# A change to a kernel

A Trainium2 kernel in raw Bass. Each change is traced through the code before it is run; then its result is given, and at the end why.

## The inputs

From the reference program:

~~~python
kernel_name = 'mk_metaformer_d2_conv_nhwc256_r4_c0e1d2'
~~~

The reference program's inputs, by name, type and shape:

~~~text
x: float32 [32, 16, 16, 64]
L0_conv_w1: float32 [3, 3, 64, 64]
L0_conv_b1: float32 [64]
L0_conv_w2: float32 [3, 3, 64, 64]
L0_conv_b2: float32 [64]
L0_ffn_router_w: float32 [8, 64]
L0_ffn_w1: float32 [8, 64, 64]
L0_ffn_b1: float32 [8, 64]
L0_ffn_w2: float32 [8, 64, 64]
L0_ffn_b2: float32 [8, 64]
L1_conv_Wd: float32 [8, 64, 64]
L1_conv_Wc: float32 [64, 512]
L1_conv_bc: float32 [64]
L1_ffn_Wr: float32 [64, 8]
L1_ffn_br: float32 [8]
L1_ffn_W1: float32 [8, 64, 64]
L1_ffn_b1: float32 [8, 64]
L1_ffn_g1: float32 [8, 64]
L1_ffn_be1: float32 [8, 64]
L1_ffn_m1: float32 [8, 64]
L1_ffn_v1: float32 [8, 64]
L1_ffn_W2: float32 [8, 64, 64]
L1_ffn_b2: float32 [8, 64]
L1_ffn_g2: float32 [8, 64]
L1_ffn_be2: float32 [8, 64]
L1_ffn_m2: float32 [8, 64]
L1_ffn_v2: float32 [8, 64]
L1_ffn_Wo: float32 [8, 64, 64]
L1_ffn_bo: float32 [8, 64]
~~~

## The kernel

This version passes the check below. Parts that the changes do not touch are left out, as marked.

~~~python
from contextlib import ExitStack
import concourse.bass as bass
from concourse import mybir
ALU = mybir.AluOpType
ACT = mybir.ActivationFunctionType
AX = mybir.AxisListType
F32 = mybir.dt.float32
F32R = mybir.dt.float32r
P = 128
B, H, W, C = 32, 16, 16, 64
E = 8
T = 4
NP = B // 2
KP = E // 2
CH = P * T
NB = NP // 2
T2 = 2 * T
# ... lines 18 to 21 left out
LAG = 4
NM = NB + LAG
# ... lines 24 to 26 left out
VECS = ["L0_ffn_b1", "L1_ffn_b1", "L1_ffn_g1", "L1_ffn_be1", "L1_ffn_m1", "L1_ffn_v1",
# ... lines 28 to 34 left out
def wait(eng, sem, value):
    if isinstance(value, int) and value <= 0:
        return
    eng.wait_ge(sem, value)
def rep(ap, axis, n):
    shape = list(ap.shape)
    shape[axis] = n
    return ap.broadcast_to(shape)
def metaformer_kernel(nc, a, out):
    ctx = ExitStack()
    with ctx:
        def sb(name, shape, dt=F32):
            return ctx.enter_context(nc.sbuf_tensor(name, shape, dt))
        sems = {}
# ... lines 49 to 59 stand in the diff
        two_ident = sb("two_ident", [P, C])
        half_mean = sb("half_mean", [P, P])
        sel_f = sb("sel_f", [P, KP, P])
        sel = sb("sel", [P, KP, P], F32R)
# ... lines 64 to 72 left out
        w1f = sb("w1f", [P, E * C])
        w1s = sb("w1s", [P, 2, E * C], F32R)
# ... lines 75 to 79 left out
        wdT = sb("wdT", [C, 8, 2, C])
# ... lines 81 to 95 stand in the diff
        veps = sb("veps", [P, 16])
# ... lines 97 to 107 left out
        YZ = sb("YZ", [P, NP, 2, C])
# ... lines 109 to 122 left out
        cs = sb("cs", [P, T2 * P], F32R)
# ... lines 124 to 129 stand in the diff
        one2 = sb("one2", [P, T2, E])
# ... lines 131 to 136 left out
        xcn = Zd[:, 0:NP // 2, :].rearrange("p i (u c) -> p (i u) c", c=C)
        xnc = YZ[:, :, :, :].rearrange("p (v i) t c -> p v (i t) c", v=2)
        hlc = xn[:, :, :].bitcast(F32R).rearrange("p (v i) (t s c) -> p v (i t) s c", v=2, t=2, s=2)
        fsum = sb("fsum", [P, T2, C])
        feat = Td[:, 8:10, :].rearrange("p i (u c) -> p (i u) c", u=2)
        featT = Td[0:C, 0:4, :].rearrange("p i n -> p (i n)")
        fl = sb("fl", [P, 4, T, E])
# ... lines 144 to 150 stand in the diff
        S = sem
        x_in = [S(f"x_in{g}") for g in range(NG)]
        x_first = [S(f"x_first{half}") for half in range(2)]
# ... lines 154 to 159 stand in the diff
        conv_wT, conv_wTs, conv_v, conv_vs = S("conv_wT"), S("conv_wTs"), S("conv_v"), S("conv_vs")
# ... lines 161 to 233 left out
        mix_centred = S("mix_centred")
# ... lines 235 to 241 stand in the diff
        conv_copied = S("conv_copied")
        mix_back_done = S("mix_back_done")
        mix_added = S("mix_added")
        ffn_T = S("ffn_T")
        ffn_T_copied = S("ffn_T_copied")
        batch_sum = S("batch_sum")
        rt_tensor = S("rt_tensor")
        rt_logits = S("rt_logits")
        rt_vector = S("rt_vector")
        rt_scalar = S("rt_scalar")
        rt_exp_table = S("rt_exp_table")
        rt_spread = S("rt_spread")
        rt_copied_vector = S("rt_copied_vector")
        rt_copied_scalar = S("rt_copied_scalar")
        const_added = S("const_added")
        layer1_done = S("layer1_done")
        layer1_relu = S("layer1_relu")
        layer2_done = S("layer2_done")
        layer2_scaled = S("layer2_scaled")
        layer3_done = S("layer3_done")
        ffn_y_copied = S("ffn_y_copied")
        ffn_y_back = S("ffn_y_back")
        ffn_added = S("ffn_added")
        stored = S("stored")
        x_dram = a["x"].rearrange("b h w c -> (b h w c)").rearrange("(i p n) -> p i n", p=P, n=T * C)
        o_dram = out.rearrange("b h w c -> (b h w c)").rearrange("(i p n) -> p i n", p=P, n=T * C)
        def blk(t, b):
            return t[:, bass.ds(2 * b, 2), :].rearrange("p i (t c) -> p (i t) c", c=C)
        def slots(g):
            return slice(0 if g < NB else T2, T2 if g < LAG else 2 * T2)
# ... lines 272 to 282 left out
        def halves(j):
            return slice(C * j, C * (j + 1))
# ... lines 285 to 288 left out
        def _(sp):
            for half in range(2):
                first = slice(GP // 2 * half, GP // 2 * (half + 1))
                sp.dma_start(x[:, first, :], x_dram[:, first, :]).then_inc(x_first[half], 16)
            for g in range(1, NG):
# ... lines 294 to 300 stand in the diff
            for half in range(2):
                s = slice(C * half, C * (half + 1))
                sp.dma_start(vec_rows[ROW_GB1:ROW_GB1 + 1, s], a["L0_conv_b1"].rearrange("(a c) -> a c", a=1)).then_inc(w_vec, 16)
                sp.dma_start(vec_rows[ROW_GB2:ROW_GB2 + 1, s], a["L0_conv_b2"].rearrange("(a c) -> a c", a=1)).then_inc(w_vec, 16)
                sp.dma_start(vec_rows[ROW_ROUTER:NROWS, s], a["L0_ffn_router_w"]).then_inc(w_vec, 16)
            sp.dma_start(vec_rows[ROW_BC:ROW_BC + 1, 0:C], a["L1_conv_bc"].rearrange("(a c) -> a c", a=1)).then_inc(w_vec, 16)
            for half in range(2):
                s = slice(C * half, C * (half + 1))
                sp.dma_start(w1f[s, :].rearrange("p (e h) -> p e h", e=E), a["L0_ffn_w1"].rearrange("e c h -> c e h")).then_inc(w_moe, 16)
                sp.dma_start(b2rows[E * half:E * (half + 1), :], a["L0_ffn_b2"]).then_inc(w_moe, 16)
                sp.dma_start(w2[s, :, :], a["L0_ffn_w2"].rearrange("(k two) h c -> two h k c", two=2)[half]).then_inc(w_moe, 16)
                sp.dma_start(wd[s, :, :], a["L1_conv_Wd"].rearrange("(k two) c e -> two c k e", two=2)[half]).then_inc(w_conv, 16)
            sp.dma_start(wc[:, :, :], a["L1_conv_Wc"].rearrange("o (d e) -> o d e", d=8)).then_inc(w_conv, 16)
# ... lines 314 to 331 stand in the diff
            g.memset(neg_half[:, :], -0.5).then_inc(consts, 1)
            g.memset(pos_half[:, :], 0.5).then_inc(consts, 1)
            g.memset(eps_vec[:, 0:T2], EPS_C).then_inc(consts, 1)
# ... lines 335 to 341 stand in the diff
            g.memset(half_mean[:, :], 0.0).then_inc(consts, 1)
# ... lines 343 to 354 left out
            fill(ident[:, :], 1.0, 0, [[-1, P]]).then_inc(consts, 1)
# ... lines 356 to 361 left out
            for base in (0, -E):
# ... lines 363 to 369 stand in the diff
                g.tensor_scalar(veps[:, :], mv2[:, gr % 2, :, 1], EPS_C, None, ALU.add).then_inc(tok_var_eps, 1)
# ... lines 371 to 402 left out
            for i, (n, bn) in enumerate((("1", bn1), ("2", bn2))):
                pool.wait_ge(bn_pow, i + 1)
                k = 2 + 4 * i
                g.tensor_tensor(bn[:, 0, :], bn_t[:, 2 * i + 1, :], col("L1_ffn_g" + n), ALU.mult).then_inc(bn_step, 1)
                g.tensor_tensor(bn_t[:, 2 * i, :], col("L1_ffn_b" + n), col("L1_ffn_m" + n), ALU.subtract).then_inc(bn_step, 1)
                pool.wait_ge(bn_step, k + 2)
                g.tensor_tensor(bn_t[:, 2 * i + 1, :], bn_t[:, 2 * i, :], bn[:, 0, :], ALU.mult).then_inc(bn_step, 1)
                pool.wait_ge(bn_step, k + 3)
                g.tensor_tensor(bn[:, 1, :], bn_t[:, 2 * i + 1, :], col("L1_ffn_be" + n), ALU.add).then_inc(bn_step, 1)
# ... lines 412 to 419 stand in the diff
# ... lines 420 to 422 left out
                gx = blk(xn, b).rearrange("p (i t) c -> p i t c", t=T)
                gb = rep(gate[:, 2 * b:2 * b + 2, :].rearrange("p i (o c) -> p i o c", o=1), 2, T)
                g.tensor_tensor(gx, gx, gb, ALU.mult).then_inc(gated, 1)
                pool.wait_ge(gated, b)
                g.tensor_tensor(blk(x, b), blk(x, b), blk(xn, b), ALU.add).then_inc(x1_ready, 1)
# ... lines 428 to 473 left out
            def mix_rstd(g_):
                sl = slots(g_)
# ... lines 476 to 479 left out
                g.tensor_tensor(veps[:, sl], mv[:, sl, 1], eps_vec[:, sl], ALU.add).then_inc(mix_var_eps, 1)
                pool.wait_ge(mix_var_eps, g_ + 1)
# ... lines 482 to 488 stand in the diff
# ... lines 489 to 491 left out
# ... lines 492 to 498 stand in the diff
                    pool.wait_ge(mix_normed, g_)
                    g.tensor_tensor(fsum[:, :, :], fsum[:, :, :], xnc[:, (g_ - 1) % 2, T2:2 * T2], ALU.add).then_inc(batch_sum, 1)
            pool.wait_ge(rt_vector, R_CTAB)
            ct = rep(ctab[:, :].rearrange("p (o n) -> p o n", o=1), 1, 2)
            with g.Fori(0, NB) as b:
                g.tensor_tensor(x[:, bass.ds(2 * b, 2), :], x[:, bass.ds(2 * b, 2), :], ct, ALU.add).then_inc(const_added, 1)
        @block.vector
        def _(dve):
            v = nc.vector
            def over(col, n, c=C):
                return rep(col.rearrange("p (n o) -> p n o", o=1), 2, c)
# ... lines 510 to 679 left out
            def mix_stat(g_, part):
                b, s0 = (g_ - LAG, T2) if part else (g_, 0)
# ... lines 682 to 686 left out
                if part:
                    dve.wait_ge(mix_added, 2 * b + 2)
# ... lines 689 to 695 stand in the diff
# ... lines 696 to 707 left out
            def mix_sub(g_):
# ... lines 709 to 722 stand in the diff
                i = 2 * b + q
                dve.wait_ge(mix_back_done, i + 1)
                v.tensor_tensor(x[:, i, :], x[:, i, :], bank[4 + q][:, 0:T * C], ALU.add).then_inc(mix_added, 1)
# ... lines 726 to 813 left out
            for half in range(2):
                flat = b2sel[halves(half), :, :, :].rearrange("p k s e -> p (k s e)")
                step = 2 * E + 2
# ... lines 817 to 822 stand in the diff
            v.tensor_tensor(gx, gx, gb, ALU.mult).then_inc(first_x1, 1)
            dve.wait_ge(first_x1, 1)
            v.tensor_tensor(blk(x, 0), blk(x, 0), blk(xn, 0), ALU.add).then_inc(first_x1, 1)
# ... lines 826 to 829 left out
# ... lines 830 to 836 stand in the diff
# ... lines 837 to 898 left out
            for b in range(NM - 2):
# ... lines 900 to 904 left out
                if b + 3 < NM:
                    mix_aggr(b + 3)
# ... lines 907 to 917 stand in the diff
            rstep(R_FEATT, v.tensor_copy(featT[:, :], bank[1][0:C, :]))
            dve.wait_ge(rt_logits, 1)
            brb = rep(br[:, :].rearrange("p (o e) -> p o e", o=1), 1, T)
            rstep(R_LOG, v.tensor_tensor(fl[:, 0], bank[0][:, 0:T * E].rearrange("p (t e) -> p t e", t=T), brb, ALU.add))
            dve.wait_ge(rt_vector, R_LOG)
            rstep(R_MAX, v.tensor_reduce(fm[:, 0, :], fl[:, 0], AX.X, ALU.max))
            dve.wait_ge(rt_vector, R_MAX)
# ... lines 925 to 927 left out
            dve.wait_ge(rt_vector, R_SUM)
            rstep(R_REC, v.reciprocal(fm[:, 2, :], fm[:, 1, :]))
            dve.wait_ge(rt_vector, R_REC)
            rstep(R_W, v.tensor_tensor(fl[:, 3], fl[:, 2], over(fm[:, 2, :], T, E), ALU.mult))
            dve.wait_ge(rt_vector, R_W)
# ... lines 933 to 973 stand in the diff
            def z_diagonals(gr):
                act_e.wait_ge(Z0_ready, gr + 1)
                act_e.wait_ge(diag_zero, 1)
                for j in range(2):
                    last = s.activation(on_diag(Zd, gr, j), YZ[halves(j), GP * gr:GP * (gr + 1), 1, :], ACT.Copy)
# ... lines 979 to 1031 left out
            act_e.wait_ge(cols_ready, 1)
# ... lines 1033 to 1040 stand in the diff
            act_e.wait_ge(conv_wT, 1)
            s.activation(wdT[:, :, 0, :], bank[6][0:C, :].rearrange("p (d c) -> p d c", d=8), ACT.Copy).then_inc(conv_wTs, 1)
            ns_copy(7)
            gate_relu(0)
            s.activation(wdT[:, :, 1, :], bank[6][0:C, :].rearrange("p (d c) -> p d c", d=8), ACT.Copy).then_inc(conv_wTs, 1)
            gate_tanh(0)
            ns_copy(8)
            s.activation(wcT[:, :, :].rearrange("p d c -> p (d c)"), bank[7][0:C, :], ACT.Copy).then_inc(conv_wTs, 1)
# ... lines 1049 to 1063 left out
            def evac_c(b, q):
# ... lines 1065 to 1067 left out
                s.activation(cs[:, CH * q:CH * (q + 1)], bank[6 + q][:, :], ACT.Copy).then_inc(weights_T_copied, 1)
            def evac_y(b, q):
                act_e.wait_ge(second_done, KP * (2 * b + q + 1))
                wait(act_e, moe_y_back, 2 * b + q - 1)
                s.activation(yTs[:, q, :], bank[4 + q][:, 0:2 * P], ACT.Copy).then_inc(moe_y_copied, 1)
            def gelu(b, n):
                N = 8 * b + n
                act_e.wait_ge(hidden_done, N + 1)
# ... lines 1076 to 1087 stand in the diff
                act_e.wait_ge(mix_T, i + 1)
                wait(act_e, conv_done, i - 1)
                src = bank[6 + q][:, :].rearrange("p (t i r w) -> p i r w t", t=T, i=2, r=H)
                for j in range(2):
                    dst = xp[:, 2 * q + j, 1:H + 1, 1:W + 1].rearrange("p r (w t) -> p r w t", t=T)
                    last = s.activation(dst, src[:, j], ACT.Copy)
                last.then_inc(mix_padded, 1)
            def mix_bias(b, q):
                i = 2 * b + q
# ... lines 1097 to 1105 stand in the diff
# ... lines 1106 to 1144 left out
            for b in range(NM - 1):
                if b + 1 < NB:
                    mix_pad(b + 1, 0)
                if 0 <= b < NB:
# ... lines 1149 to 1195 stand in the diff
            def rows_out(gr):
# ... lines 1197 to 1360 left out
            def moe_second(b, n):
# ... lines 1362 to 1369 left out
                for half in range(2):
                    last = t.matmul(bank[4 + q][C * half:C * (half + 1), 0:2 * P], w2[:, k, :],
                                    scaled[:, n % 2, 2 * P * half:2 * P * (half + 1)], start=False, stop=(k == KP - 1))
                last.then_inc(second_done, 1)
            def back(yt, s_yT, s_yo, b, q):
                pe.wait_ge(s_yT, 2 * b + q + 1)
                o = bank[4 + q][:, 2 * P:4 * P].rearrange("p (h j c) -> p j h c", h=2, j=2)
# ... lines 1377 to 1395 stand in the diff
                wait(pe, conv_copied, i - 1)
                for d, (dx, dy) in enumerate(DIRECTIONS):
                    src = xp[:, 2 * q:2 * q + 2, 1 - dy:1 - dy + H, 1 - dx:1 - dx + W]
                    last = t.matmul(bank[q][:, :], vconv[:, d, :, :].rearrange("p s c -> p (s c)"), src,
                                    start=(d == 0), stop=(d == 7))
                last.then_inc(conv_done, 1)
            def mix_back(b, q):
# ... lines 1403 to 1407 left out
                for j in range(T):
# ... lines 1409 to 1426 stand in the diff
            for b in range(NB):
                more = b + 1 < NB
                for n in range(8):
# ... lines 1430 to 1441 left out
                    if n == 3 and b:
# ... lines 1443 to 1450 stand in the diff
                back(yTs, moe_y_copied, moe_y_back, b, 0)
            moe_second(NB - 1, 6)
            moe_second(NB - 1, 7)
            back(yTs, moe_y_copied, moe_y_back, NB - 1, 1)
            pe.wait_ge(hidden_gelu, 8 * NB)
            pe.wait_ge(hidden_scaled, 8 * NB)
            for b in range(NM - 3):
# ... lines 1458 to 1472 stand in the diff
                    for k in range(KP):
# ... lines 1474 to 1571 stand in the diff
        'L1_ffn_be2', 'L1_ffn_m2', 'L1_ffn_v2', 'L1_ffn_Wo', 'L1_ffn_bo']
# ... lines 1573 to 1592 left out
~~~

## The check

Each version is built for the chip and then run in the instruction-level simulator with its race detector on. The run must end, and the outputs must be finite and agree with the reference within bounds. A version can fail by a data race, a semaphore race, a deadlock, NaN or inf, wrong values, a read of memory that it has not written, or a refusal by the build. The simulator fills memory that was never written with NaN and refuses most reads of bytes that still belong to an earlier tile. The race detector takes semaphore waits and drains, with what follows from them, as order. Queue order serves between TensorE's matmuls and transposes, except in the row-tile case below; on another engine it does not order a compute instruction's write after an earlier compute instruction's read, whatever the distance. It also counts as data races, when nothing orders them, two engines on one PSUM bank and 32-partition quadrant, reads included; two matmuls from different row tiles of one tiling mode into one bank and quadrant; and two Pool instructions in which different Q7 cores both read or both write the same 16 partitions, the cores being counted from each operand's start partition. A wait on an engine's compute instruction covers its earlier compute instructions. Most reads of SBUF or PSUM bytes last written under another tensor's name are refused, padding included.

## Change 1, to the kernel above

~~~diff
--- before.py
+++ after.py
@@ -49,11 +49,12 @@
         def sem(name):
             sems[name] = ctx.enter_context(nc.semaphore(name))
             return sems[name]
-        bank = [ctx.enter_context(nc.psum_tensor(f"bank{i}", [P, 512], F32)) for i in range(8)]
+        pair = [ctx.enter_context(nc.psum_tensor(f"pair{i}", [P, 2, 512], F32)) for i in range(4)]
+        bank = [pair[i // 2][:, i % 2, :] for i in range(8)]
         x = sb("x", [P, NP, T * C])
         xn = sb("xn", [P, NP, T * C])
         gate = sb("gate", [P, NP, C])
-        xs_ffn = sb("xs_ffn", [P, NB, T2 * P], F32R)
+        xs_ffn = sb("xs_ffn", [P, NB, CH])
         ident = sb("ident", [P, P])
         two_ident15 = sb("two_ident15", [P, C])
         same_img = sb("same_img", [P, P])
@@ -81,15 +82,16 @@
         wcT = sb("wcT", [C, 8, C])
         vconv = sb("vconv", [P, 8, 2, C], F32R)
         f1f = sb("f1f", [P, E * C])
-        f1s = sb("f1s", [P, 2, E * C], F32R)
-        f2 = sb("f2", [P, KP, P])
+        f2 = sb("f2", [P, KP, C])
         fo = sb("fo", [P, KP, C])
+        fo2 = sb("fo2", [P, E, C])
         bo = sb("bo", [2 * E, C])
         wr = sb("wr", [C, E])
         br = sb("br", [P, E])
         bn1 = sb("bn1", [P, 2, KP])
         bn2 = sb("bn2", [P, 3, KP])
         bn_t = sb("bn_t", [P, 4, KP])
+        neg_shift2 = sb("neg_shift2", [P, KP, 2])
         stats = sb("stats", [P, 16, 6])
         mv2 = sb("mv", [P, 2, 16, 2])
         mv = mv2[:, 0]
@@ -124,6 +126,9 @@
         act = sb("act", [P, 2, CH])
         scaled = sb("scaled", [P, 2, CH])
         yTs = sb("yTs", [P, 2, 2 * P])
+        hid1 = sb("hid1", [P, 2, 2, CH])
+        hid2 = sb("hid2", [P, 2, 2, CH])
+        yTf = sb("yTf", [P, 2, 2 * P])
         lg = sb("lg", [P, T2, E])
         tmp = sb("tmp", [P, T2, E])
         one1 = sb("one1", [P, T2, E])
@@ -144,7 +149,7 @@
         fm = sb("fm", [P, 4, T])
         whl = sb("whl", [P, T, 2, E], F32R)
         wT = sb("wT", [2 * E, T * P], F32R)
-        wspread = YZ[:, :, :, :].rearrange("p (k i) t c -> p k (i t c)", k=KP)
+        wspread = YZ[:, :, :, :].rearrange("p (k i) t c -> p k (i t c)", k=KP).rearrange("p k (u t n) -> p k u t n", u=2, t=T)
         b2sel = sb("b2sel", [P, KP, 2, E])
         u16 = sb("u16", [2 * E, C])
         ctab = sb("ctab", [P, T * C])
@@ -154,6 +159,7 @@
         w_gate, w_moe, w_conv, w_ffn, w_vec = S("w_gate"), S("w_moe"), S("w_conv"), S("w_ffn"), S("w_vec")
         consts, consts_v, zeroed = S("consts"), S("consts_v"), S("zeroed")
         vecs_ready, cols_ready = S("vecs_ready"), S("cols_ready")
+        neg_shift_dup = S("neg_shift_dup")
         w_hi, w_lo, f2_scaled, b2_sel, diag_zero = (S(n) for n in ("w_hi", "w_lo", "f2_scaled", "b2_sel", "diag_zero"))
         own_zero = S("own_zero")
         bn_step, bn_pow, s2_spread = S("bn_step"), S("bn_pow"), S("s2_spread")
@@ -235,7 +241,6 @@
         mix_normed = S("mix_normed")
         mix_high_ready = S("mix_high_ready")
         mix_low_ready = S("mix_low_ready")
-        mix_low_last = S("mix_low_last")
         mix_T = S("mix_T")
         mix_padded = S("mix_padded")
         conv_done = S("conv_done")
@@ -294,7 +299,7 @@
                 sp.dma_start(x[:, GP * g:GP * (g + 1), :], x_dram[:, GP * g:GP * (g + 1), :]).then_inc(x_in[g], 16)
             sp.dma_start(gw1[:, :], a["L0_conv_w1"][1, 1]).then_inc(w_gate, 16)
             sp.dma_start(gw2[:, :], a["L0_conv_w2"][1, 1]).then_inc(w_gate, 16)
-            sp.wait_ge(zeroed, 3)
+            sp.wait_ge(zeroed, 2)
             for name in VECS:
                 sp.dma_start(vec_rows[ROW[name]:ROW[name] + KP, :],
                              a[name].rearrange("(k two) h -> k (two h)", two=2)).then_inc(w_vec, 16)
@@ -314,18 +319,27 @@
             for half in range(2):
                 s = slice(C * half, C * (half + 1))
                 sp.dma_start(f1f[s, :].rearrange("p (e h) -> p e h", e=E), a["L1_ffn_W1"].rearrange("e c h -> c e h")).then_inc(w_ffn, 16)
-                sp.dma_start(f2[s, :, s], a["L1_ffn_W2"].rearrange("(k two) h o -> two h k o", two=2)[half]).then_inc(w_ffn, 16)
+                sp.dma_start(f2[s, :, :], a["L1_ffn_W2"].rearrange("(k two) h o -> two h k o", two=2)[half]).then_inc(w_ffn, 16)
                 sp.dma_start(fo[s, :, :], a["L1_ffn_Wo"].rearrange("(k two) h c -> two h k c", two=2)[half]).then_inc(w_ffn, 16)
+                sp.dma_start(fo2[s, :, :], a["L1_ffn_Wo"].rearrange("e h c -> h e c")).then_inc(w_ffn, 16)
             for part in range(2):
                 sp.dma_start(bo[E * part:E * (part + 1), :], a["L1_ffn_bo"]).then_inc(w_ffn, 16)
             sp.dma_start(wr[:, :], a["L1_ffn_Wr"]).then_inc(w_ffn, 16)
             sp.dma_start(br[:, :], rep(a["L1_ffn_br"].rearrange("(a e) -> a e", a=1), 0, P)).then_inc(w_ffn, 16)
-            with sp.Fori(0, NP) as i:
-                sp.wait_ge(ffn_added, i + 1)
-                sp.dma_start(o_dram[:, bass.ds(i, 1), :], x[:, bass.ds(i, 1), :]).then_inc(stored, 16)
-            sp.wait_ge(stored, 16 * NP)
-        R_FEAT, R_FEATT, R_LOG, R_MAX, R_SUB, R_SUM, R_REC, R_W, R_WH, R_WL, R_U16, R_CTAB = range(1, 13)
-        W_GATE, W_VEC, W_MOE, W_CONV, W_FFN = 32, 16 * (len(VECS) + 7), 96, 48, 16 * 10
+            for b in range(NB):
+                sp.wait_ge(ffn_added, b + 1)
+                sp.dma_start(o_dram[:, 2 * b:2 * b + 2, :], x[:, 2 * b:2 * b + 2, :]).then_inc(stored, 16)
+            sp.wait_ge(stored, 16 * NB)
+        R_U16, R_FEAT, R_FEATT, R_LOG, R_MAX, R_SUB, R_SUM, R_REC, R_W, R_WH, R_WL, R_CTAB = range(1, 13)
+        W_GATE, W_VEC, W_MOE, W_CONV, W_FFN = 32, 16 * (len(VECS) + 7), 96, 48, 16 * 12
+        def pair_of(product, n):
+            if product == "layer1":
+                at = 2 * n - 1 + max(0, (n - 3) // 4) if n else 0
+            elif product == "layer2":
+                at = 2 * n + 2 + max(0, (n - 2) // 4)
+            else:
+                at = 9 * n + 13
+            return pair[(3, 1, 0)[at % 3]]
         @block.gpsimd
         def _(pool):
             g = nc.gpsimd
@@ -335,7 +349,6 @@
             g.memset(eps_vec[:, T2:2 * T2], EPS_T).then_inc(consts, 1)
             g.memset(vec_rows[:, :], 0.0).then_inc(zeroed, 1)
             g.memset(b2rows[:, :], 0.0).then_inc(zeroed, 1)
-            g.memset(f2[:, :, :], 0.0).then_inc(zeroed, 1)
             g.memset(ident[:, :], 0.0).then_inc(consts, 1)
             g.memset(two_ident15[:, :], 0.0).then_inc(consts, 1)
             g.memset(two_ident[:, :], 0.0).then_inc(consts, 1)
@@ -363,7 +376,7 @@
                 pool.wait_ge(consts, n)
                 fill(sel_f[:, :, :].rearrange("p k (u h) -> p k u h", u=2), 1.0, base, [[-2, KP], [-1, 2], [0, C]]).then_inc(consts, 1)
                 n += 1
-            pool.wait_ge(zeroed, 3)
+            pool.wait_ge(zeroed, 2)
             def tok_rstd(gr):
                 pool.wait_ge(tok_mean_var, gr + 1)
                 wait(pool, tok_rstd_ready, gr)
@@ -412,8 +425,7 @@
             pool.wait_ge(bn_step, 10)
             g.tensor_scalar(bn2[:, 2, :], bn2[:, 1, :], -1.0, None, ALU.mult).then_inc(bn_step, 1)
             for i, (lo, src, high) in enumerate(((router[:, 1, :], cols[:, ROW_ROUTER:NROWS], router[:, 0, :]),
-                                                 (w1s[:, 1, :], w1f[:, :], w1s[:, 0, :]),
-                                                 (f1s[:, 1, :], f1f[:, :], f1s[:, 0, :]))):
+                                                 (w1s[:, 1, :], w1f[:, :], w1s[:, 0, :]))):
                 pool.wait_ge(w_hi, i + 1)
                 g.tensor_tensor(lo, src, high.bitcast(F32), ALU.subtract).then_inc(w_lo, 1)
             def moe_x1(b):
@@ -482,7 +494,7 @@
                 wait(pool, mix_normed, g_ - 1)
                 g.tensor_tensor(rstdc[:, g_ % 2, sl], veps[:, sl], neg_half[:, sl], ALU.pow).then_inc(mix_rstd_ready, 1)
             def mix_low(g_):
-                sl = slots(g_)
+                sl = slice(0, T2)
                 pool.wait_ge(mix_high_ready, g_ + 1)
                 g.tensor_tensor(hlc[:, g_ % 2, sl, 1, :], xnc[:, g_ % 2, sl], hlc[:, g_ % 2, sl, 0, :].bitcast(F32),
                                 ALU.subtract).then_inc(mix_low_ready, 1)
@@ -492,7 +504,7 @@
             for g_ in range(2, NM + 1):
                 if g_ < NM:
                     mix_rstd(g_)
-                if g_ - 1 < NM - 1:
+                if g_ - 1 < NB:
                     mix_low(g_ - 1)
                 if LAG <= g_ - 1 < NM - 2:
                     wait(pool, batch_sum, g_ - 1 - LAG)
@@ -689,7 +701,8 @@
                 else:
                     dve.wait_ge(moe_added, 2 * b + 2)
                 for t in range(T2):
-                    last = v.bn_stats(stats[:, s0 + t, :], blk(x, b)[:, t, :])
+                    at = 2 * (t % T) + t // T if part else t
+                    last = v.bn_stats(stats[:, s0 + at, :], blk(x, b)[:, t, :])
                 last.then_inc(mix_slot_stats, 1)
             def mix_aggr(g_):
                 dve.wait_ge(mix_slot_stats, min(g_ + 1, NB) + max(g_ + 1 - LAG, 0))
@@ -709,14 +722,20 @@
                 dve.wait_ge(mix_mean_var, g_ + 1)
                 wait(dve, mix_normed, g_)
                 for b, s0 in mix_parts(g_):
-                    last = v.tensor_tensor(xcn[:, s0:s0 + T2], blk(x, b), over(mv[:, s0:s0 + T2, 0], T2), ALU.subtract)
+                    if s0:
+                        xb = blk(x, b).rearrange("p (i t) c -> p t i c", t=T)
+                        mean = rep(mv[:, s0:s0 + T2, 0].rearrange("p (t i o) -> p t i o", t=T, o=1), 3, C)
+                        last = v.tensor_tensor(xcn[:, s0:s0 + T2].rearrange("p (t i) c -> p t i c", t=T), xb, mean, ALU.subtract)
+                    else:
+                        last = v.tensor_tensor(xcn[:, 0:T2], blk(x, b), over(mv[:, 0:T2, 0], T2), ALU.subtract)
                 last.then_inc(mix_centred, 1)
             def mix_mult(g_):
                 sl = slots(g_)
                 dve.wait_ge(mix_centred, g_ + 1)
                 dve.wait_ge(mix_rstd_ready, g_ + 1)
-                wait(dve, mix_low_ready, g_ - 1)
-                wait(dve, mix_high_ready, g_ - 1)
+                wait(dve, mix_low_ready, min(g_ - 1, NB))
+                wait(dve, mix_high_ready, min(g_ - 1, NB))
+                wait(dve, ffn_T, g_ - 1 - LAG)
                 wait(dve, batch_sum, g_ - 1 - LAG)
                 v.tensor_tensor(xnc[:, g_ % 2, sl], xcn[:, sl], over(rstdc[:, g_ % 2, sl], sl.stop - sl.start), ALU.mult).then_inc(mix_normed, 1)
             def mix_add(b, q):
@@ -817,6 +836,9 @@
                 for part in range(2):
                     first = E * part + half
                     v.tensor_copy(flat[:, first:first + (KP - 1) * step + 1:step], bn2[halves(half), 1, :]).then_inc(b2_sel, 1)
+            for half in range(2):
+                for two in range(2):
+                    v.tensor_copy(neg_shift2[halves(half), :, two], bn2[halves(two), 2, :]).then_inc(neg_shift_dup, 1)
             dve.wait_ge(gate_ready, 1)
             gx = blk(xn, 0).rearrange("p (i t) c -> p i t c", t=T)
             gb = rep(gate[:, 0:2, :].rearrange("p i (o c) -> p i o c", o=1), 2, T)
@@ -830,7 +852,9 @@
             row_sums(3)
             dve.wait_ge(s2_spread, 1)
             dve.wait_ge(w_ffn, W_FFN)
-            v.tensor_tensor(f2[:, :, :], f2[:, :, :], bank[6][:, :].rearrange("p (k n) -> p k n", n=P), ALU.mult).then_inc(f2_scaled, 1)
+            for j in range(2):
+                s2 = bank[6][halves(j), :].rearrange("p (k n) -> p k n", n=P)[:, :, halves(j)]
+                v.tensor_tensor(f2[halves(j), :, :], f2[halves(j), :, :], s2, ALU.mult).then_inc(f2_scaled, 1)
             dve.wait_ge(conv_vs, 1)
             v8 = bank[7][:, :].rearrange("p (d o) -> p d o", d=8)
             v.tensor_tensor(vconv[:, :, 1, :], v8, vconv[:, :, 0, :].bitcast(F32), ALU.subtract).then_inc(conv_vs, 1)
@@ -907,11 +931,10 @@
                 mix_mult(b + 2)
                 if b + 3 < NM:
                     mix_sub(b + 3)
-            dve.wait_ge(mix_high_ready, NM)
-            sl, u = slots(NM - 1), (NM - 1) % 2
-            v.tensor_tensor(hlc[:, u, sl, 1, :], xnc[:, u, sl], hlc[:, u, sl, 0, :].bitcast(F32), ALU.subtract).then_inc(mix_low_last, 1)
             def rstep(n, ins):
                 ins.then_inc(rt_vector, 1)
+            dve.wait_ge(rt_tensor, 1)
+            rstep(R_U16, v.tensor_tensor(u16[:, :], bank[4][0:2 * E, 0:C], bo[:, :], ALU.add))
             dve.wait_ge(rt_tensor, 2)
             rstep(R_FEAT, v.tensor_copy(feat[:, :, :].rearrange("p t c -> p (t c)"), bank[0][:, 0:T * C]))
             dve.wait_ge(rt_tensor, 3)
@@ -933,41 +956,38 @@
             rstep(R_WH, v.tensor_copy(whl[:, :, 0, :], fl[:, 3]))
             dve.wait_ge(rt_vector, R_WH)
             rstep(R_WL, v.tensor_tensor(whl[:, :, 1, :], fl[:, 3], whl[:, :, 0, :].bitcast(F32), ALU.subtract))
-            rstep(R_U16, v.tensor_tensor(u16[:, :], bank[4][0:2 * E, 0:C], bo[:, :], ALU.add))
-            dve.wait_ge(rt_spread, 1)
-            v.tensor_copy(wspread[:, 0, :], bank[0][:, :]).then_inc(rt_copied_vector, 1)
-            def ffn_scale(b, n):
+            def spread_in(k):
+                dve.wait_ge(rt_spread, k + 1)
+                v.tensor_copy(wspread[:, k].rearrange("p u t n -> p (u t n)"), bank[4][:, :]).then_inc(rt_copied_vector, 1)
+            def ffn_scale(n):
                 k = n % KP
-                dve.wait_ge(layer2_done, 8 * b + n + 1)
-                wait(dve, layer3_done, 8 * b + n - 1)
-                v.scalar_tensor_tensor(out=scaled[:, n % 2, :], in0=bank[2 + n % 2][:, :], scalar=bn2[:, 2, k:k + 1],
-                                       in1=wspread[:, k, :], op0=ALU.max, op1=ALU.mult).then_inc(layer2_scaled, 1)
-            def ffn_add(b, q):
-                dve.wait_ge(ffn_y_back, 2 * b + q + 1)
+                dve.wait_ge(layer2_done, n + 1)
+                wait(dve, layer3_done, n - 1)
+                if k % 2:
+                    dve.wait_ge(rt_copied_scalar, k // 2 + 1)
+                else:
+                    dve.wait_ge(rt_copied_vector, k // 2 + 1)
+                for u in range(2):
+                    h = pair_of("layer2", n)[:, u, :].rearrange("p (j n) -> p j n", j=2)
+                    w = rep(wspread[:, k, u].rearrange("p (o t) n -> p o (t n)", o=1), 1, 2)
+                    v.scalar_tensor_tensor(out=hid2[:, n % 2, u, :].rearrange("p (j n) -> p j n", j=2), in0=h,
+                                           scalar=neg_shift2[:, k, u:u + 1], in1=w, op0=ALU.max, op1=ALU.mult).then_inc(layer2_scaled, 1)
+            def ffn_add(b):
+                dve.wait_ge(ffn_y_back, b + 1)
                 dve.wait_ge(const_added, b + 1)
-                xi = x[:, bass.ds(2 * b + q, 1), :].rearrange("p o n -> p (o n)")
-                v.tensor_tensor(xi, xi, bank[4 + q][:, 2 * P:4 * P], ALU.add).then_inc(ffn_added, 1)
-            dve.wait_ge(rt_copied_vector, 1)
-            ffn_scale(0, 0)
-            dve.wait_ge(rt_copied_scalar, 1)
-            ffn_scale(0, 1)
-            dve.wait_ge(rt_spread, 3)
-            v.tensor_copy(wspread[:, 2, :], bank[0][:, :]).then_inc(rt_copied_vector, 1)
+                xb = x[:, 2 * b:2 * b + 2, :].rearrange("p i n -> p (i n)")
+                v.tensor_tensor(xb, xb, pair_of("back", b)[:, 0, :], ALU.add).then_inc(ffn_added, 1)
+            spread_in(0)
+            dve.wait_ge(neg_shift_dup, 4)
+            ffn_scale(0)
+            spread_in(2)
             dve.wait_ge(rt_tensor, 5)
-            rstep(R_CTAB, v.tensor_copy(ctab[:, :], bank[5][:, 0:T * C]))
-            dve.wait_ge(rt_copied_vector, 2)
-            ffn_scale(0, 2)
-            dve.wait_ge(rt_copied_scalar, 2)
-            for n in range(3, 8):
-                ffn_scale(0, n)
-            ffn_add(0, 0)
-            with v.Fori(1, NB) as b:
-                for n in range(8):
-                    ffn_scale(b, n)
-                    if n == 3:
-                        ffn_add(b + -1, 1)
-                ffn_add(b, 0)
-            ffn_add(NB - 1, 1)
+            rstep(R_CTAB, v.tensor_copy(ctab[:, :], bank[4][:, 0:T * C]))
+            for n in range(1, KP * NB):
+                ffn_scale(n)
+                if n > KP and n % KP == 1:
+                    ffn_add(n // KP - 1)
+            ffn_add(NB - 1)
         @block.scalar
         def _(act_e):
             s = nc.scalar
@@ -1033,8 +1053,6 @@
             s.activation(router[:, 0, :], cols[:, ROW_ROUTER:NROWS], ACT.Copy).then_inc(w_hi, 1)
             act_e.wait_ge(w_moe, W_MOE)
             s.activation(w1s[:, 0, :], w1f[:, :], ACT.Copy).then_inc(w_hi, 1)
-            act_e.wait_ge(w_ffn, W_FFN)
-            s.activation(f1s[:, 0, :], f1f[:, :], ACT.Copy).then_inc(w_hi, 1)
             act_e.wait_ge(consts, 30)
             s.activation(sel[:, :, :], sel_f[:, :, :], ACT.Copy).then_inc(w_hi, 1)
             ns_copy(6)
@@ -1076,12 +1094,11 @@
                 wait(act_e, hidden_scaled, N - 1)
                 s.activation(act[:, n % 2, :], bank[n % 2][:, :], ACT.Gelu, bias=cols[:, n % KP:n % KP + 1]).then_inc(hidden_gelu, 1)
             def mix_high(g_):
-                sl = slots(g_)
+                sl = slice(0, T2)
                 act_e.wait_ge(mix_normed, g_ + 1)
                 if g_ == 0:
                     act_e.wait_ge(x1_ready, NB - 1)
                 wait(act_e, mix_T, 2 * min(g_ - 1, NB))
-                wait(act_e, ffn_T, 2 * (g_ - 1 - LAG))
                 s.activation(hlc[:, g_ % 2, sl, 0, :], xnc[:, g_ % 2, sl], ACT.Copy).then_inc(mix_high_ready, 1)
             def mix_pad(b, q):
                 i = 2 * b + q
@@ -1097,9 +1114,9 @@
                 act_e.wait_ge(conv_done, i + 1)
                 wait(act_e, mix_back_done, i - 1)
                 s.activation(cvs[:, q, :], bank[q][:, :], ACT.Identity, bias=cols[:, ROW_BC:ROW_BC + 1]).then_inc(conv_copied, 1)
-            def ffn_in(b, q):
-                act_e.wait_ge(ffn_T, 2 * b + q + 1)
-                s.activation(xs_ffn[:, b, CH * q:CH * (q + 1)], bank[2 + q][:, :], ACT.Copy).then_inc(ffn_T_copied, 1)
+            def ffn_in(b):
+                act_e.wait_ge(ffn_T, b + 1)
+                s.activation(xs_ffn[:, b, :], bank[2 + b % 2][:, :], ACT.Copy).then_inc(ffn_T_copied, 1)
             act_e.wait_ge(conv_v, 1)
             s.activation(vconv[:, :, 0, :], bank[7][:, :].rearrange("p (d o) -> p d o", d=8), ACT.Copy).then_inc(conv_vs, 1)
             hi(0, 0, moe_normed, moe_high, [])
@@ -1149,47 +1166,39 @@
                     mix_bias(b, 0)
                 if 0 <= b < NB:
                     mix_bias(b, 1)
-                if b + 2 < NM:
+                if b + 2 < NB:
                     mix_high(b + 2)
                 if b + 1 < NB:
                     mix_pad(b + 1, 1)
                 if b + 2 == NM - 1:
                     s.activation(fm[:, 3, :], neg_half[:, 0:T], ACT.Exp).then_inc(rt_exp_table, 1)
                 if b + 1 >= LAG:
-                    ffn_in(b + 1 - LAG, 0)
-                    ffn_in(b + 1 - LAG, 1)
-            def evac_f(b, q):
-                act_e.wait_ge(layer3_done, KP * (2 * b + q + 1))
-                wait(act_e, ffn_y_back, 2 * b + q - 1)
-                s.activation(yTs[:, q, :], bank[4 + q][:, 0:2 * P], ACT.Copy).then_inc(ffn_y_copied, 1)
-            def first_relu(b, n):
+                    ffn_in(b + 1 - LAG)
+            def first_relu(n):
                 k = n % KP
-                act_e.wait_ge(layer1_done, 8 * b + n + 1)
-                wait(act_e, layer2_done, 8 * b + n - 1)
-                s.activation(act[:, n % 2, :], bank[6 + n % 2][:, :], ACT.Relu, scale=bn1[:, 0, k:k + 1],
+                act_e.wait_ge(layer1_done, n + 1)
+                wait(act_e, layer2_done, n - 1)
+                s.activation(hid1[:, n % 2, :, :], pair_of("layer1", n)[:, :, :], ACT.Relu, scale=bn1[:, 0, k:k + 1],
                              bias=bn1[:, 1, k:k + 1]).then_inc(layer1_relu, 1)
+            def evac_f(b):
+                act_e.wait_ge(layer3_done, KP * (b + 1))
+                wait(act_e, ffn_y_back, b)
+                s.activation(yTf[:, :, :], pair[2][:, :, 0:2 * P], ACT.Copy).then_inc(ffn_y_copied, 1)
             act_e.wait_ge(bn_step, 11)
-            first_relu(0, 0)
+            first_relu(0)
             act_e.wait_ge(rt_vector, R_SUB)
             s.activation(fl[:, 2], fl[:, 1], ACT.Exp).then_inc(rt_scalar, 1)
-            first_relu(0, 1)
+            first_relu(1)
             act_e.wait_ge(rt_tensor, 4)
             s.activation(wT[:, :], bank[1][0:2 * E, :], ACT.Copy).then_inc(rt_scalar, 1)
             for i in range(2):
                 act_e.wait_ge(rt_spread, 2 * i + 2)
-                s.activation(wspread[:, 2 * i + 1, :], bank[1][:, :], ACT.Copy).then_inc(rt_copied_scalar, 1)
-            for n in range(2, 8):
-                first_relu(0, n)
-                if n == 6:
-                    evac_f(0, 0)
-            with s.Fori(1, NB) as b:
-                for n in range(8):
-                    first_relu(b, n)
-                    if n == 2:
-                        evac_f(b + -1, 1)
-                    if n == 6:
-                        evac_f(b, 0)
-            evac_f(NB - 1, 1)
+                s.activation(wspread[:, 2 * i + 1].rearrange("p u t n -> p (u t n)"), bank[5][:, :], ACT.Copy).then_inc(rt_copied_scalar, 1)
+            for n in range(2, KP * NB):
+                first_relu(n)
+                if n > KP and n % KP == 1:
+                    evac_f(n // KP - 1)
+            evac_f(NB - 1)
         @block.tensor
         def _(pe):
             t = nc.tensor
@@ -1377,19 +1386,21 @@
                 for j in range(2):
                     last = t.transpose(o[:, j], yt[:, q, P * j:P * (j + 1)], ident[:, :])
                 last.then_inc(s_yo, 1)
-            def mix_x(g_, part, q):
-                if g_ == NM - 1:
-                    pe.wait_ge(mix_low_last, 1)
-                else:
-                    pe.wait_ge(mix_low_ready, g_ + 1)
-                if part == 0:
-                    wait(pe, mix_padded, 2 * g_ + q - 1)
-                else:
-                    wait(pe, ffn_T_copied, 2 * (g_ - LAG) + q - 1)
+            def mix_x(g_, q):
+                pe.wait_ge(mix_low_ready, g_ + 1)
+                wait(pe, mix_padded, 2 * g_ + q - 1)
                 for j in range(T):
-                    last = t.transpose(bank[(2 if part else 6) + q][:, P * j:P * (j + 1)],
-                                       hlc[:, g_ % 2, T2 * part + T * q + j, :, :].rearrange("p s c -> p (s c)").bitcast(F32), ident[:, :])
-                last.then_inc(ffn_T if part else mix_T, 1)
+                    last = t.transpose(bank[6 + q][:, P * j:P * (j + 1)],
+                                       hlc[:, g_ % 2, T * q + j, :, :].rearrange("p s c -> p (s c)").bitcast(F32), ident[:, :])
+                last.then_inc(mix_T, 1)
+            def ffn_x(g_):
+                b = g_ - LAG
+                pe.wait_ge(mix_normed, g_ + 1)
+                wait(pe, ffn_T_copied, b - 1)
+                o = bank[2 + b % 2].rearrange("p (j t n) -> p t j n", j=2, t=T)
+                for j in range(T):
+                    last = t.transpose(o[:, j], xnc[:, g_ % 2, T2 + 2 * j:T2 + 2 * j + 2, :].rearrange("p i c -> p (i c)"), ident[:, :])
+                last.then_inc(ffn_T, 1)
             def mix_conv(b, q):
                 i = 2 * b + q
                 pe.wait_ge(mix_padded, i + 1)
@@ -1409,18 +1420,18 @@
                     last = t.matmul(bank[4 + q][:, C * j:C * (j + 1)], cvs[:, q, j:CH:T], two_ident[:, :], start=True, stop=True)
                 last.then_inc(mix_back_done, 1)
             gate_conv1(1)
-            pe.wait_ge(f2_scaled, 1)
+            pe.wait_ge(f2_scaled, 2)
             moe_x(0, 0)
             pe.wait_ge(conv_vs, 2)
             moe_x(0, 1)
             gate_conv2(1)
-            pe.wait_ge(w_lo, 3)
+            pe.wait_ge(w_lo, 2)
             moe_logits(0, 0)
             moe_logits(0, 1)
             gate_spread(1)
             pe.wait_ge(gate_ready, 2)
             pe.wait_ge(conv2_tanh, 2)
-            pe.wait_ge(w_hi, 4)
+            pe.wait_ge(w_hi, 3)
             pe.wait_ge(ns_YZ_copied, 2 * STEPS)
             moe_c(0, 0)
             moe_c(0, 1)
@@ -1443,8 +1454,8 @@
                         back(yTs, moe_y_copied, moe_y_back, b - 1, 1)
                     if n == 7 and not more:
                         pe.wait_ge(weights_T_copied, 2 * NB)
-                        mix_x(0, 0, 0)
-                        mix_x(0, 0, 1)
+                        mix_x(0, 0)
+                        mix_x(0, 1)
                 if more:
                     moe_c(b + 1, 0)
                     moe_c(b + 1, 1)
@@ -1458,15 +1469,14 @@
                 if 0 <= b < NB:
                     mix_conv(b, 0)
                 if b + 1 < NB:
-                    mix_x(b + 1, 0, 0)
-                    mix_x(b + 1, 0, 1)
+                    mix_x(b + 1, 0)
+                    mix_x(b + 1, 1)
                 if 0 <= b < NB:
                     mix_conv(b, 1)
                     mix_back(b, 0)
                     mix_back(b, 1)
                 if b + 1 >= LAG:
-                    mix_x(b + 1, 1, 0)
-                    mix_x(b + 1, 1, 1)
+                    ffn_x(b + 1)
                 if b == NB:
                     pe.wait_ge(b2_sel, 4)
                     pe.wait_ge(mix_added, 2 * NB)
@@ -1474,98 +1484,111 @@
                         last = t.matmul(bank[4][0:2 * E, 0:C], b2sel[:, k, :, :].rearrange("p s e -> p (s e)"), fo[:, k, :],
                                         start=(k == 0), stop=(k == KP - 1))
                     last.then_inc(rt_tensor, 1)
-            def ffn1(b, n):
-                q, k = n // KP, n % KP
-                wait(pe, layer1_relu, 8 * b + n - 1)
-                if n == 0:
-                    pe.wait_ge(ffn_T_copied, 2 * b + 2)
-                src = xs_ffn[:, bass.ds(b, 1), CH * q:CH * (q + 1)].rearrange("p o n -> p (o n)")
-                for part in range(2):
-                    last = t.matmul(bank[6 + n % 2][:, :], f1s[:, part, P * k:P * (k + 1)], src,
-                                    start=(part == 0), stop=(part == 1))
+            def ffn1(n):
+                b, k = n // KP, n % KP
+                if k == 0:
+                    pe.wait_ge(ffn_T_copied, b + 1)
+                wait(pe, layer2_scaled, 2 * (n - 2))
+                if n > KP and n % KP == 3:
+                    pe.wait_ge(ffn_added, n // KP - 1)
+                for r in range(2):
+                    for u in range(2):
+                        e = 2 * k + u
+                        last = t.matmul(pair_of("layer1", n)[halves(u), r, :], f1f[halves(r), C * e:C * (e + 1)], xs_ffn[halves(r), b, :],
+                                        start=True, stop=True)
                 last.then_inc(layer1_done, 1)
-            def ffn2(b, n):
+            def ffn2(n):
                 k = n % KP
-                pe.wait_ge(layer1_relu, 8 * b + n + 1)
-                wait(pe, layer2_scaled, 8 * b + n - 1)
-                t.matmul(bank[2 + n % 2][:, :], f2[:, k, :], act[:, n % 2, :], start=True, stop=True).then_inc(layer2_done, 1)
-            def ffn3(b, n):
-                q, k = (n // KP) % 2, n % KP
+                pe.wait_ge(layer1_relu, n + 1)
+                if n > KP and n % KP == 3:
+                    pe.wait_ge(ffn_added, n // KP - 1)
+                for u in range(2):
+                    for r in range(2):
+                        last = t.matmul(pair_of("layer2", n)[halves(r), u, :], f2[halves(u), k, :], hid1[halves(u), n % 2, r, :],
+                                        start=True, stop=True)
+                last.then_inc(layer2_done, 1)
+            def ffn3(n):
+                b, k = n // KP, n % KP
                 if k == 0:
-                    wait(pe, ffn_y_copied, 2 * b + q - 1)
-                    wait(pe, ffn_added, 2 * b + q - 1)
-                pe.wait_ge(layer2_scaled, 8 * b + n + 1)
-                for half in range(2):
-                    last = t.matmul(bank[4 + q][C * half:C * (half + 1), 0:2 * P], fo[:, k, :],
-                                    scaled[:, n % 2, 2 * P * half:2 * P * (half + 1)], start=(k == 0), stop=(k == KP - 1))
+                    wait(pe, ffn_y_copied, b)
+                pe.wait_ge(layer2_scaled, 2 * n + 2)
+                for u in range(2):
+                    for r in range(2):
+                        for half in range(2):
+                            last = t.matmul(pair[2][halves(half), r, 0:2 * P], fo2[halves(r), 2 * k + u, :],
+                                            hid2[halves(r), n % 2, u, :].rearrange("p (j h u n) -> p h u j n", j=2, h=2, u=2)[:, half],
+                                            start=(k == 0 and u == 0), stop=(k == KP - 1 and u == 1))
                 last.then_inc(layer3_done, 1)
+            def ffn_back(b):
+                pe.wait_ge(ffn_y_copied, b + 1)
+                wait(pe, layer2_scaled, 2 * (KP * b + KP + 1))
+                o = pair_of("back", b)[:, 0, :].rearrange("p (r h j c) -> p r j h c", r=2, h=2, j=2)
+                for r in range(2):
+                    for j in range(2):
+                        last = t.transpose(o[:, r, j], yTf[:, r, P * j:P * (j + 1)], ident[:, :])
+                last.then_inc(ffn_y_back, 1)
             pe.wait_ge(conv_copied, 2 * NB)
             pe.wait_ge(mix_padded, 2 * NB)
             pe.wait_ge(batch_sum, NB - 2)
             for q in range(2):
-                t.matmul(bank[0][:, 0:T * C], half_mean[:, :], fsum[:, T * q:T * (q + 1), :].rearrange("p t c -> p (t c)"),
+                t.matmul(bank[0][:, 0:T * C], half_mean[:, :], fsum[:, q:T2:2, :],
                          start=(q == 0), stop=False)
             for g_ in (NM - 2, NM - 1):
                 pe.wait_ge(mix_normed, g_ + 1)
                 for q in range(2):
-                    s0 = T2 + T * q
+                    s0 = T2 + q
                     last = t.matmul(bank[0][:, 0:T * C], half_mean[:, :],
-                                    xnc[:, g_ % 2, s0:s0 + T, :].rearrange("p t c -> p (t c)"),
+                                    xnc[:, g_ % 2, s0:2 * T2:2, :],
                                     start=False, stop=(g_ == NM - 1 and q == 1))
             last.then_inc(rt_tensor, 1)
-            mix_x(NM - 2, 1, 0)
-            mix_x(NM - 2, 1, 1)
+            ffn_x(NM - 2)
             pe.wait_ge(rt_vector, R_FEAT)
             for j in range(T):
                 last = t.transpose(bank[1][0:C, P * j:P * (j + 1)], feat[:, j, :], ident[:, :])
             last.then_inc(rt_tensor, 1)
-            mix_x(NM - 1, 1, 0)
-            mix_x(NM - 1, 1, 1)
-            ffn1(0, 0)
+            ffn_x(NM - 1)
+            ffn1(0)
             pe.wait_ge(rt_vector, R_FEATT)
             for j in range(T):
                 last = t.matmul(bank[0][:, E * j:E * (j + 1)], featT[:, P * j:P * (j + 1)], wr[:, :], start=True, stop=True)
             last.then_inc(rt_logits, 1)
-            ffn1(0, 1)
-            pe.wait_ge(ffn_T_copied, 2 * NB)
-            pe.wait_ge(f2_scaled, 1)
-            ffn2(0, 0)
+            pe.wait_ge(ffn_T_copied, NB)
+            ffn1(1)
             pe.wait_ge(rt_vector, R_WL)
             for j in range(T):
                 last = t.transpose(bank[1][0:2 * E, P * j:P * (j + 1)], whl[:, j, :, :].rearrange("p s e -> p (s e)").bitcast(F32), ident[:, :])
             last.then_inc(rt_tensor, 1)
-            ffn2(0, 1)
+            def weights_out(k):
+                for u in range(2):
+                    one = rep(sel[0:2 * E, k, C * u:C * u + 1], 1, P)
+                    last = t.matmul(bank[4 + k % 2][:, 2 * P * u:2 * P * (u + 1)], one, wT[:, :].rearrange("p (t n) -> p t n", t=T)[:, :, 0:C],
+                                    start=True, stop=True)
+                last.then_inc(rt_spread, 1)
             pe.wait_ge(rt_scalar, 2)
-            for k in range(KP):
-                if k == 2:
-                    pe.wait_ge(rt_vector, R_U16)
-                    for j in range(T):
-                        last = t.matmul(bank[5][:, C * j:C * (j + 1)], wT[:, P * j:P * (j + 1)].bitcast(F32), u16[:, :], start=True, stop=True)
-                    last.then_inc(rt_tensor, 1)
-                    pe.wait_ge(rt_copied_vector, 1)
-                if k == 3:
-                    pe.wait_ge(rt_copied_scalar, 1)
-                t.matmul(bank[k % 2][:, :], sel[0:2 * E, k, :], wT[:, :], start=True, stop=True).then_inc(rt_spread, 1)
-            for n in range(2, 8):
-                ffn1(0, n)
-                if n >= 3:
-                    ffn2(0, n - 1)
-                if n - 2 == KP:
+            weights_out(0)
+            weights_out(1)
+            pe.wait_ge(f2_scaled, 2)
+            ffn2(0)
+            pe.wait_ge(rt_copied_vector, 1)
+            weights_out(2)
+            pe.wait_ge(rt_copied_scalar, 1)
+            weights_out(3)
+            pe.wait_ge(rt_copied_vector, 2)
+            for j in range(T):
+                last = t.matmul(bank[4][:, C * j:C * (j + 1)], wT[:, P * j:P * (j + 1)].bitcast(F32), u16[:, :], start=True, stop=True)
+            last.then_inc(rt_tensor, 1)
+            for n in range(1, KP * NB):
+                if n + 1 < KP * NB:
+                    ffn1(n + 1)
+                ffn2(n)
+                if n > KP and n % KP == 1:
+                    ffn_back(n // KP - 1)
+                if n == 1:
                     pe.wait_ge(rt_vector, R_CTAB)
-                ffn3(0, n - 2)
-            back(yTs, ffn_y_copied, ffn_y_back, 0, 0)
-            with t.Fori(1, NB) as b:
-                for n in range(8):
-                    ffn1(b, n)
-                    ffn2(b, n - 1)
-                    ffn3(b, n - 2)
-                    if n == 3:
-                        back(yTs, ffn_y_copied, ffn_y_back, b + -1, 1)
-                back(yTs, ffn_y_copied, ffn_y_back, b, 0)
-            ffn2(NB, -1)
-            ffn3(NB, -2)
-            ffn3(NB, -1)
-            back(yTs, ffn_y_copied, ffn_y_back, NB - 1, 1)
+                    pe.wait_ge(rt_copied_scalar, 2)
+                ffn3(n - 1)
+            ffn3(KP * NB - 1)
+            ffn_back(NB - 1)
 _INS = ['x', 'L0_conv_w1', 'L0_conv_b1', 'L0_conv_w2', 'L0_conv_b2', 'L0_ffn_router_w', 'L0_ffn_w1', 'L0_ffn_b1',
         'L0_ffn_w2', 'L0_ffn_b2', 'L1_conv_Wd', 'L1_conv_Wc', 'L1_conv_bc', 'L1_ffn_Wr', 'L1_ffn_br', 'L1_ffn_W1',
         'L1_ffn_b1', 'L1_ffn_g1', 'L1_ffn_be1', 'L1_ffn_m1', 'L1_ffn_v1', 'L1_ffn_W2', 'L1_ffn_b2', 'L1_ffn_g2',
~~~

### Trace

1. The hunks, in order.
 - `bank[i]` becomes a slice of four two-bank `pair` tensors; `xs_ffn` becomes F32.
 - `f1s` goes and `f2` narrows. `fo2`, `neg_shift2`, `hid1`, `hid2`, `yTf` are added, and `wspread` is re-viewed as `[P,k,u,t,n]`.
 - `neg_shift_dup` is added; `mix_low_last` goes.
 - SP: `zeroed` 3→2, `fo2` loads, stores per block. `R_U16` moves first, `W_FFN` is 192, `pair_of` is added.
 - Pool: no `f2` memset, no `f1s` low part, `mix_low` only on slots 0:T2.
 - DVE: part-1 slots reordered to `(t i)`, `neg_shift2` copies, `f2` scaling in two halves, new spread, `ffn_scale` and `ffn_add`.
 - ACT: `mix_high` narrowed; `ffn_in`, `first_relu`, `evac_f` redone.
 - PE: `ffn_x`, 64-row tiles in `ffn1/2/3`, `ffn_back`, `weights_out`, one unrolled loop of 32 steps.

2. Setup counts. `w_ffn` gets 4 DMAs × 2 halves + 2 + 2 = 12, so 192 agrees. `zeroed` has two memsets. `w_hi` is router, `w1s`, `sel` = 3; `w_lo` is 2. `f2_scaled` rises twice and is waited at 2. These agree.

3. `neg_shift2` copies read `bn2[:, 2, :]`, written with `bn_step` 11 (2 + 4 + 4 + 1). Does DVE wait for 11, or only for 10, which `bn2[:, 1, :]` needs? That wait lies in lines left out, so this stays open and carries no verdict. Its readers wait on `neg_shift_dup` 4.

4. Slot order. `at = 2 * (t % T) + t // T` puts pair i, sub-token t at 2t+i. `mix_sub` writes xcn through `"p (t i) c -> p t i c"` with three free dims, and the mean uses the same order. `fsum[:, q:T2:2, :]` and `xnc[..., s0:2 * T2:2, :]` pick i=q. `ffn_x` transposes `T2+2j : T2+2j+2`, giving partition `(i c)` and columns `(image, t, n)`. These are consistent.

5. xnc reuse. `mix_mult(11)` waits `ffn_T` 6, that is `ffn_x(9)`, issued in PE trip 8 before `b == NB`'s matmuls. `mix_low_ready` caps at 8, the number of `mix_low` calls. `wspread` overlays xnc in YZ: k=1 covers v=0 slots 8..15 and k=3 covers v=1 slots 8..15. Its writers wait on `rt_spread`, from PE after `ffn_x(11)`, and a wait covers earlier PE instructions. Closed.

6. Router steps. `rt_vector` rises in the order U16, FEAT, FEATT, LOG, MAX, SUB, SUM, REC, W, WH, WL, CTAB, matching the new range. `weights_out(0)` writes bank 4 after `R_WL`, so U16 has read it. Bank 4's second spread waits `rt_copied_vector` 1, the constant matmul waits 2, and `ffn3(0)` waits `R_CTAB` and `rt_copied_scalar` 2. No cycle appears: `spread_in(2)` follows `ffn_scale(0)`, which needs `ffn2(0)`, issued before `weights_out(2)`.

7. Row tiles. `ffn1` uses row tile r into bank r of the pair; `ffn2` uses row tile u into bank u; `ffn3` uses r into bank r of `pair[2]`. The TensorE page of the Trainium skill takes the row tile from the operands' start partition, so two row tiles never share a bank and quadrant here.

8. Rotation in `pair_of`, by hand, in issue order:
 - `ffn1(0)`=0, `ffn1(1)`=1, `ffn2(0)`=2, `ffn1(2)`=3, `ffn2(1)`=4, `ffn1(3)`=5, `ffn2(2)`=6, `ffn1(4)`=7, `ffn2(3)`=8, `ffn1(5)`=9, `ffn2(4)`=10.
 - Loop n=5: `ffn1(6)` = 2·6−1+0 = 11, `ffn2(5)` = 12, `ffn_back(0)` = 13.
 - Loop n=6: `ffn1(7)` = 13 + (4//4) = 14, `ffn2(6)` = 14+1 = 15. Loop n=7: `ffn1(8)` = 16.
 Each entry reuses the pair of the entry three before.

9. First trips. `ffn1(2)` (3) reuses 0, `ffn1(0)`, read by `first_relu(0)`: PE's earlier `ffn2(0)` waited `layer1_relu` 1. `ffn1(3)` (5) reuses `ffn2(0)`: `wait(pe, layer2_scaled, 2 * (n - 2))` is 2, both halves of scale 0. `ffn2(1)` (4) reuses `ffn1(1)`: `layer1_relu` 2. `ffn_back(0)` (13) reuses `ffn2(4)`: `layer2_scaled` 10. All these close.

10. After the back entry. `ffn1(7)` (14) reuses 11: both are 2 mod 3, hence `pair[0]`. Entry 11 is `ffn1(6)`, read by `first_relu(6)`. Does anything order that read before this write? It needs `layer1_relu` 7.
 - `ffn1(7)` waits `layer2_scaled` 10, meaning scales 0..4, which rest on relus 0..4.
 - `n > KP and n % KP == 3` waits `ffn_added` at 7//4 − 1 = 0, which is vacuous.
 - Earlier on PE, `ffn2(5)` waited `layer1_relu` 6, that is relus 0..5. `ffn_back(0)` waited `ffn_y_copied` 1, from `evac_f(0)`, which ACT issues after `first_relu(5)` and before `first_relu(6)`.
 - `ffn3(4)` waits `ffn_y_copied` 1 and `layer2_scaled` 10 again.
 `layer1_relu` 7 is first waited in `ffn2(6)`, after `ffn1(7)`. Nothing orders the two, so PE may overwrite banks 0 and 1 while ACT reads them.

11. Neighbours. `ffn2(6)` (15) reuses 12, `ffn2(5)`, read by `ffn_scale(5)`. It waits only `layer1_relu` 7 and has no `ffn_added` wait, as 6 % 4 = 2; relu 6 needs `layer2_done` 5, not scale 5. `ffn1(8)` (16) reuses 13, `ffn_back(0)`, read by `ffn_add(0)`. `ffn_add(0)` follows `ffn_scale(5)`, so `layer2_scaled` 12 does not cover it. Both are unordered too. The period is 9 entries, so every later block repeats them: `ffn1(11)` at 23 reuses `ffn1(10)` at 20.

12. Does any build or hang fault come earlier? A wait at 0 is harmless. DVE `ffn_add(0)` needs `ffn_back(0)`, which needs scale 4 and `evac_f(0)`; `evac_f(0)` needs `ffn3(3)`, issued in loop n=4. No cycle. The SBUF total cannot be formed from the printed lines.

13. Weighing. The missing order between `first_relu(6)` and `ffn1(7)` on `pair[0]` is a structural gap that holds on every schedule for a detector based on waits. The PSUM page says the engines need explicit guarding by bank and quadrant. The step-3 question would be the same kind of fault. The forecast is a data race on PSUM, around block 1 of the final expert loop.

Verdict before the run: it fails with a data race (chance of passing: 7 in 100).

### Result

The version failed with a data race.

~~~text
PsumBankConflict: PSUM bank conflict (core 0): PE WRITE(pair0) and the earlier Activation READ(pair0) both use PSUM bank 0, partitions 0-31, and nothing orders them: the earlier instruction is Activation instruction #266 and engine PE is only synchronized with Activation instructions through #265.
Prior Instruction I-3031 : ACT Activation wait:S[layer2_done]>=5 out=[dt.float32@hid1_set:[[2048, 128], [1, 1024]]] in=[dt.float32@pair0_set:[[1024, 128], [1, 1024]], dt.float32@bn1_set+6:[[8, 128], [1, 1]], dt.float32@bn1_set+2:[[8, 128], [1, 1]], 0] func=ActivationFunctionType.Relu  update:S[layer1_relu]++1
Current Instruction I-4992 :  PE Matmult wait:S[ffn_added]>=0 out=[dt.float32@pair0_set:[[1024, 64], [1, 512]]] in=[dt.float32@xs_ffn_set+512:[[4096, 64], [1, 512]], dt.float32@f1f_set+384:[[512, 64], [1, 64]]] start_tensor_calc=True stop_tensor_calc=True tile_size=(64, 64) tile_position=(0, 0) 
~~~

## Trying a fix

Step 10 found this: Activation #266 is `first_relu(6)`, the PE Matmult is `ffn1(7)` on pair0, and its `ffn_added` wait is 0. Step 11's neighbours need waits too. Separately, `ffn_back(7)` waits `layer2_scaled` 66, although 32 scales raise it only to 64: a deadlock.

~~~diff
--- before.py
+++ after.py
@@ -1491,4 +1491,6 @@
                 wait(pe, layer2_scaled, 2 * (n - 2))
                 if n > KP and n % KP == 3:
+                    pe.wait_ge(layer1_relu, n)
+                if n > KP and n % KP == 0:
                     pe.wait_ge(ffn_added, n // KP - 1)
                 for r in range(2):
@@ -1501,6 +1503,6 @@
                 k = n % KP
                 pe.wait_ge(layer1_relu, n + 1)
-                if n > KP and n % KP == 3:
-                    pe.wait_ge(ffn_added, n // KP - 1)
+                if n > KP and n % KP == 2:
+                    pe.wait_ge(layer2_scaled, 2 * n)
                 for u in range(2):
                     for r in range(2):
@@ -1522,5 +1524,5 @@
             def ffn_back(b):
                 pe.wait_ge(ffn_y_copied, b + 1)
-                wait(pe, layer2_scaled, 2 * (KP * b + KP + 1))
+                wait(pe, layer2_scaled, min(2 * (KP * b + KP + 1), 2 * KP * NB))
                 o = pair_of("back", b)[:, 0, :].rearrange("p (r h j c) -> p r j h c", r=2, h=2, j=2)
                 for r in range(2):
~~~

`ffn1(7)` now waits for relu 6, `ffn2(6)` for scale 5 and `ffn1(8)` for `ffn_add(0)`; the pattern repeats every nine entries. Each awaited producer depends only on PE work already issued, so no cycle appears. The cap of 64 lets `ffn_back(7)` run, and scale 31 follows `ffn_add(6)`, the last reader of `pair[1]`. The remaining risk is a fault in numerics or left-out lines that the race hid. Chance of passing: 86 in 100.

The patched version passed the check.

The run confirms the repair as a whole, though not on a chip; no run tested the cap or either neighbour's wait alone. It cures the fault. `ffn1(7)` and `ffn1(8)` keep `wait(pe, layer2_scaled, 2 * (n - 2))`, which adds no order: `ffn3(4)` already waited for 10, and `ffn_added` 1 follows scale 5. The new waits give up overlaps that reused a bank still being read, and every part of the change stays.

## Why change 1 failed

The deciding rule is the check's: two engines on one PSUM bank and quadrant need an order, reads included. The PSUM page of the Trainium skill says the hardware does not arbitrate and that colliding reads return wrong data, so an overlap on a chip would do harm (not run). Before the change, `ffn1` waited on `layer1_relu` for its own alternating bank.

The second fault was read from the code and never shown by a run: a wait for at least a count that its semaphore never reaches does not end.

The trace in hindsight. The forecast was right; steps 8 and 10 decided it, naming the exact pair.

Step 1 miscounts: the loop `for n in range(1, KP * NB)` has 31 trips for the 32 products, since `ffn1(0)` and `ffn2(0)` are issued outside it. The forecast does not rest on this.

Step 12 asks only for a fault before the race, and its "No cycle" is true of the chain it follows. It does not look at the last trip. `ffn_back(NB - 1)` waits 2 * (4 * 7 + 4 + 1) = 66 on `layer2_scaled`, which ends at 64, so PE would wait for ever there. The race came first, so this was not run; the patched version caps the wait.

Step 11's two further gaps are real in the code. The patched version closes them with `layer2_scaled` 2 * 6 = 12 before `ffn2(6)` and `ffn_added` 8 // 4 - 1 = 1 before `ffn1(8)`.

Step 3 rested on left-out lines; no hunk of the patch touches the copies that change 1 added, and the passing run reported nothing there.

To carry over. When PSUM pairs rotate over an irregular sequence, list every product with its index and test each write against the reader of the last earlier entry on the same pair, especially after an extra entry such as `ffn_back`. Here that is mostly the entry three back, but indices are skipped at the end: `ffn_back(7)` at 76 reuses the pair of `ffn_back(6)` at 67. Compare the last trip's wait value with the semaphore's total increments.
